# A change to a kernel

A Trainium2 kernel in raw Bass. Each change is traced through the code before it is run; then its result is given, and at the end why.

## The inputs

From the reference program:

~~~python
kernel_name = 'mk_hybrid_d1_jaxref_r8_f1da94'
~~~

The reference program's inputs, by name, type and shape:

~~~text
L0_attn_a_x: float32 [4, 512, 128]
L0_attn_a_qkv_w: float32 [128, 384]
L0_attn_a_qkv_b: float32 [384]
L0_attn_a_qn_scale: float32 [8]
L0_attn_a_qn_bias: float32 [8]
L0_attn_a_kn_scale: float32 [8]
L0_attn_a_kn_bias: float32 [8]
L0_attn_a_ttt_gate: float32 [128, 512]
L0_attn_a_ttt_val: float32 [128, 512]
L0_attn_a_ttt_proj: float32 [512, 128]
L0_attn_a_proj_w: float32 [128, 128]
L0_attn_a_proj_b: float32 [128]
L0_attn_b_g: float32 [1, 1, 128]
L0_attn_b_b: float32 [1, 1, 128]
L0_attn_b_w_qkv: float32 [128, 3072]
L0_attn_b_w_out: float32 [1024, 128]
L0_attn_b_b_out: float32 [128]
L0_ffn_We: float32 [8, 128, 128]
L0_ffn_be: float32 [8, 128]
L0_ffn_Wg: float32 [128, 8]
L0_ffn_bg: float32 [8]
~~~

## The kernel

This version passes the check below. Parts that the changes do not touch are left out, as marked.

~~~python
from contextlib import ExitStack
import concourse.bass as bass
from concourse import mybir
F32 = mybir.dt.float32
F32R = mybir.dt.float32r
BF16 = mybir.dt.bfloat16
ALU = mybir.AluOpType
ACT = mybir.ActivationFunctionType
AX = mybir.AxisListType
P = 128
BATCH, SEQ = 4, 512
TOK = BATCH * SEQ
NT = TOK // P
TPB = SEQ // P
QH, QD = 16, 8
HID = 4 * P
NC = HID // P
# ... lines 18 to 21 left out
HEADS, DH = 16, 64
NP = HEADS // 2
FRAME = 32
NE = 8
LN_EPS = 1e-5
NEG = -1e30
class Tile:
    def __init__(self, i, j, base=0):
        self.i, self.j, self.base = i, j, base
        self.ring = j % 2
    def done(self, n=1, k=1):
        return self.i * (2 * k) + (self.j * k + n + self.base * k)
    def cols(self, width=P):
        return bass.ds(self.i * (2 * width) + self.j * width, width)
    def number(self):
        return 2 * self.i + self.j if isinstance(self.i, int) else None
# ... lines 38 to 41 left out
def pipeline(e, *stages, count=NT):
    last = max(lag for lag, _ in stages)
    start = last + last % 2
    def turn(i, j, base):
        for lag, step in stages:
            if i is not None or 0 <= j - lag < count:
                step(Tile(0 if i is None else i, j - lag, base))
    def run(base=0):
        for s in range(start):
            turn(None, s, base)
        if start < count:
            with e.Fori(start // 2, count // 2) as i:
                for j in range(2):
                    turn(i, j, base)
        for s in range(max(start, count), count + last):
            turn(None, s, base)
    return run
class Chain:
    def __init__(self, e, sem, start=0):
        self.e, self.sem, self.n = e, sem, start
    def __call__(self, ins):
        ins.then_inc(self.sem, 1)
        self.n += 1
        self.e.wait_ge(self.sem, self.n)
        return self.n
def mm3(e, out, ah, al, bh, bl, start=True, stop=True):
    e.matmul(out, ah, bh, start=start, stop=False)
    e.matmul(out, ah, bl, start=False, stop=False)
    return e.matmul(out, al, bh, start=False, stop=stop)
class Kernel:
    def __init__(self, nc, ctx, args, out):
        self.nc, self.ctx = nc, ctx
        self.a, self.out = args, out
        sb, ps = self.sb, self.ps
        self.x = sb("x", [P, NT, P])
        self.ident = sb("ident", [P, P])
        self.ones = sb("ones", [P, P])
        self.mean = sb("mean", [P, NT])
        self.rstd = sb("rstd", [P, NT])
        self.stats = sb("stats", [P, NT, 6])
# ... lines 82 to 88 stand in the diff
        self.lng, self.lnb = sb("lng", [P, 1]), sb("lnb", [P, 1])
        self.s_late, self.s_bias, self.s_parts = self.sem("late"), self.sem("bias"), self.sem("parts")
        self.gradient_sems()
        self.schulz_sems()
    def first_attention_tensors(self, ctx):
        sb = lambda name, shape, dt=F32: ctx.enter_context(self.nc.sbuf_tensor(name, shape, dt))
        self.qkv = sb("qkv", [P, NT, 3 * P])
        self.qkT = sb("qkT", [P, 2, TOK])
        self.ssq = sb("ssq", [P, NT * 2 * QH])
        self.gv = sb("gv", [P, 2 * HID])
        self.gvh, self.gvl = sb("gvh", [P, 2 * HID], F32R), sb("gvl", [P, 2 * HID], F32R)
        self.proj, self.projT = sb("proj", [P, NC, P]), sb("projT", [P, HID])
        self.pTh, self.pTl = sb("pTh", [P, HID], F32R), sb("pTl", [P, HID], F32R)
        self.zeros = sb("zeros", [P, HID], BF16)
        self.be = sb("be", [P, NT, P])
        self.pw, self.pb = sb("proj_w", [P, P]), sb("proj_b", [P, 1, P])
        self.wqkv = sb("wqkv", [P, 3 * HEADS * DH])
    def sb(self, name, shape, dt=F32):
        return self.ctx.enter_context(self.nc.sbuf_tensor(name, shape, dt))
    def ps(self, name, shape, dt=F32):
        return self.ctx.enter_context(self.nc.psum_tensor(name, shape, dt))
    def sem(self, name):
        return self.ctx.enter_context(self.nc.semaphore(name))
    def take_stats(self, e, tile):
        return e.bn_stats(self.stats[:, bass.ds(tile, 1), :], self.x[:, bass.ds(tile, 1), :])
    def ln_vector(self, e, s_var, s_root, s_ln):
        st, w = self.stats, self.lnw
        c = Chain(e, s_ln)
        c(e.tensor_tensor(w[:, 0, :], st[:, :, 1], st[:, :, 4], ALU.subtract))
        c(e.tensor_tensor(w[:, 1, :], w[:, 0, :], w[:, 0, :], ALU.mult))
        c(e.tensor_tensor(w[:, 2, :], st[:, :, 2], st[:, :, 5], ALU.add))
        c(e.scalar_tensor_tensor(w[:, 3, :], w[:, 1, :], P / 4.0, w[:, 2, :], ALU.mult, ALU.add))
        c(e.tensor_scalar(w[:, 3, :], w[:, 3, :], 1.0 / P, LN_EPS, ALU.mult, ALU.add))
        e.sem_inc(s_var, 1)
        c(e.tensor_tensor(w[:, 0, :], st[:, :, 1], st[:, :, 4], ALU.add))
        c(e.tensor_scalar(self.mean[:, :], w[:, 0, :], 0.5, None, ALU.mult))
        e.wait_ge(s_root, 1)
        c(e.reciprocal(self.rstd[:, :], w[:, 1, :]))
        return c.n
    def ln_scalar(self, e, s_var, s_root):
        e.preload_act_table(ACT.Sqrt)
        e.wait_ge(s_var, 1)
        e.activation(self.lnw[:, 1, :], self.lnw[:, 3, :], ACT.Sqrt).then_inc(s_root, 1)
    def qkv_phase(self):
        nc, sem = self.nc, self.sem
        x, qkv, qkT, ident, ssq = self.x, self.qkv, self.qkT, self.ident, self.ssq
        s_x = [sem(f"p_x{g}") for g in range(BATCH)]
        s_w, s_unit, s_fast, s_cst = sem("p_w"), sem("p_unit"), sem("p_fast"), sem("p_cst")
        s_stat, s_var, s_root, s_ln, s_shift = (sem("p_" + n) for n in ("stat", "var", "root", "ln", "shift"))
        s_xn, s_xT, s_xTs, s_qkv, s_out, s_sq, s_ss, s_rt, s_gd, s_inv, s_m, s_s, s_b, s_T, s_e, s_k = (
            sem("p_" + n) for n in "xn xT xTs qkv out sq ss rt gd inv m s b T e k".split())
        s_pt, s_ptc, s_pre = sem("p_pt"), sem("p_ptc"), sem("p_pre")
        with ExitStack() as c:
            sb = lambda n, s, d=F32: c.enter_context(nc.sbuf_tensor("p_" + n + "_", s, d))
            ps = lambda n, s, d=F32: c.enter_context(nc.psum_tensor("p_" + n + "_", s, d))
            w, bias = sb("w", [P, 3 * P]), sb("bias", [P, 3 * P])
            scale, shift_ = sb("scale", [P, 2, QD]), sb("shift", [P, 2, QD])
            scale_all, shift_all = sb("scale_all", [P, 2 * P]), sb("shift_all", [P, 2 * P])
            xn, xTs = sb("xn", [P, 2, P]), sb("xTs", [P, 2, P])
# ... lines 148 to 152 left out
            psT = [ps(f"T{r}", [P, 2, P]) for r in range(2)]
            psP = ps("P", [P, NC, P])
            block = c.enter_context(nc.Block())
            xsrc = self.a["L0_attn_a_x"].rearrange("b (t p) d -> p (b t) d", p=P)
            row = lambda name: self.a[name].rearrange("(a n) -> a n", a=1)
# ... lines 158 to 172 left out
            def _(pool):
# ... lines 174 to 186 left out
                wide = lambda ap: ap.rearrange("p (a d) -> p a d", d=P)
# ... lines 188 to 206 left out
            def _(act):
# ... lines 208 to 213 left out
                def norm(t):
                    act.wait_ge(s_xT, t.done())
                    act.activation(xn[:, t.ring, :], x[:, tile(t), :].rearrange("p a d -> p (a d)"), ACT.Identity,
                                   bias=nmr[:, tile(t)], scale=self.rstd[:, tile(t)]).then_inc(s_xn, 1)
                def copy(t):
                    act.wait_ge(s_xT, t.done() + 2)
                    act.activation(xTs[:, t.ring, :], psX[t.ring][:, :], ACT.Copy).then_inc(s_xTs, 1)
# ... lines 221 to 227 left out
                def take(t):
                    act.wait_ge(s_T, t.done() + 2)
                    act.activation(qkT[:, :, t.cols()], psT[t.ring][:, :, :], ACT.Copy).then_inc(s_e, 1)
                def keep(t):
                    act.wait_ge(s_b, t.done() + 2)
                    act.activation(qkv[:, tile(t), P:2 * P], u[:, t.ring, P:2 * P], ACT.Copy).then_inc(s_k, 1)
# ... lines 234 to 251 left out
                def turn(t):
                    pe.wait_ge(s_b, t.done() + 2)
                    pe.wait_ge(s_e, t.done())
                    pe.transpose(psT[t.ring][:, 0, :], u[:, t.ring, 0:P], ident[:, :])
                    pe.transpose(psT[t.ring][:, 1, :], u[:, t.ring, P:2 * P], ident[:, :]).then_inc(s_T, 1)
# ... lines 257 to 294 left out
    def gradient_phase(self, step):
        nc, qkv, qkT, g = self.nc, self.qkv, self.qkT, self.g
        base = step * NT
        with ExitStack() as c:
# ... lines 299 to 317 left out
                    pool.sem_inc(g["sp"], 2)
# ... lines 319 to 326 left out
                    pool.tensor_tensor(sp_[:, t.ring, :], s_[:, t.ring, :], t1[:, t.ring, :], ALU.subtract).then_inc(g["sp"], 1)
# ... lines 328 to 358 left out
            def _(pe):
# ... lines 360 to 387 left out
                def turn_d(t):
                    pe.wait_ge(g["d"], t.done())
                    pe.transpose(dTp, d[:, t.ring, :], self.ident[:, :]).then_inc(g["DT"], 1)
                def back(t):
# ... lines 392 to 394 left out
                    mm3(pe, psD[:, :], dTh[:, t.ring, :], dTl[:, t.ring, :], self.pTh[:, :], self.pTl[:, :]).then_inc(g["DH"], 1)
                def add(n, src, ready):
# ... lines 397 to 410 left out
            def _(dve):
                if step == 0:
                    for n in ("sw", "dTl", "dg"):
                        dve.sem_inc(g[n], 1)
                    dve.sem_inc(g["du"], 2)
                def swish(t):
                    dve.wait_ge(g["sig"], t.done())
                    dve.wait_ge(g["du"], t.done())
                    dve.tensor_tensor(sw[:, t.ring, :], psG[:, :], s_[:, t.ring, :], ALU.mult).then_inc(g["sw"], 1)
                def hidden(t):
# ... lines 421 to 423 left out
                    dve.tensor_tensor(h[:, t.ring, :], sw[:, t.ring, :], u_[:, t.ring, :], ALU.mult).then_inc(g["h"], 1)
                def fall(t):
                    dve.scalar_tensor_tensor(t1[:, t.ring, :], s_[:, t.ring, :], 1.0, sw[:, t.ring, :],
                                             ALU.subtract, ALU.mult).then_inc(g["t1"], 1)
                def error(t):
                    dve.wait_ge(g["PR"], t.done())
                    dve.tensor_tensor(d[:, t.ring, :], pred, qkv[:, bass.ds(t.i * 2 + t.j, 1), 2 * P:3 * P],
                                      ALU.subtract).then_inc(g["d"], 1)
                def dT_low(t):
                    dve.wait_ge(g["dTh"], t.done())
                    dve.tensor_tensor(dTl[:, t.ring, :], dTp, dTh[:, t.ring, :].bitcast(F32), ALU.subtract).then_inc(g["dTl"], 1)
                def grad_val(t):
                    dve.wait_ge(g["DH"], t.done())
                    dve.tensor_tensor(du[:, t.ring, :], psD[:, :], sw[:, t.ring, :], ALU.mult).then_inc(g["du"], 1)
                def grad_gate(t):
                    dve.wait_ge(g["w1"], t.done() + 2)
                    dve.tensor_tensor(dg[:, t.ring, :], psD[:, :], w1[:, t.ring, :], ALU.mult).then_inc(g["dg"], 1)
                pipeline(dve, (1, swish), (2, error), (1, hidden), (2, dT_low), (1, fall), (2, grad_val), (2, grad_gate))(base)
    USED = ("xt", "x", "scaled", "p0", "t0", "a1", "p1", "q1", "xt2", "x2", "a2",
            "p2", "t2", "a3", "p3", "t3", "a4", "p4", "q4", "new", "newT")
    LATE_LOADS = 10 + NT
    def load_later_weights(self, sp):
        row = lambda name: self.a[name].rearrange("(a n) -> a n", a=1)
        loads = [
            (self.we[:, :].rearrange("d (e o) -> d e o", e=NE), self.a["L0_ffn_We"].rearrange("e d o -> d e o")),
# ... lines 449 to 455 stand in the diff
            (self.pw[:, :], self.a["L0_attn_a_proj_w"]),
            (self.pb[:, 0, :], row("L0_attn_a_proj_b").broadcast_to([P, P])),
        ]
        for dst, src in loads:
            sp.dma_start(dst, src).then_inc(self.s_late, 16)
        sp.wait_ge(self.s_bias, 1)
        for t in range(NT):
            sp.dma_start(self.be[t * NE:(t + 1) * NE, t, :], self.a["L0_ffn_be"]).then_inc(self.s_late, 16)
    def part_later_weights(self, pool):
        wide = lambda ap: ap.rearrange("p (a d) -> p a d", d=P)
        times = lambda ap, n=NE: ap[:, :].unsqueeze(1).broadcast_to([P, n, P])
        v = slice(2 * HEADS * DH, 3 * HEADS * DH)
        pool.wait_ge(self.s_late, 16 * self.LATE_LOADS)
        c = Chain(pool, self.s_parts)
        for src, high, low in ((self.we[:, :], self.weh[:, :], self.wel[:, :]),
# ... lines 471 to 476 stand in the diff
        self.parts_done = c.n
    def part_attention_weights(self, pool):
        wide = lambda ap: ap.rearrange("p (a d) -> p a d", d=P)
        qk = slice(0, 2 * HEADS * DH)
        c = Chain(pool, self.s_parts, self.parts_done)
        c(pool.tensor_tensor(wide(self.wh[:, qk]), wide(self.wqkv[:, qk]),
                             self.ones[:, :].unsqueeze(1).broadcast_to([P, 2 * NE, P]), ALU.mult))
        c(pool.tensor_tensor(self.wl[:, qk], self.wqkv[:, qk], self.wh[:, qk].bitcast(F32), ALU.subtract))
    def schulz_sems(self):
        self.used = [self.sem(f"ns_used{m}") for m in range(3)]
        self.made = [self.sem(f"ns_made{m}") for m in range(3)]
        self.s_trace, self.s_norm, self.s_root, self.s_rate, self.s_nsv = (
            self.sem("ns_" + n) for n in ("trace", "norm", "root", "rate", "v"))
        self.s_gh, self.s_ph, self.s_lo = self.sem("ns_gh"), self.sem("ns_ph"), self.sem("ns_lo")
    def schulz_phase(self, step):
        nc, acc, ident = self.nc, self.acc, self.ident
        used, made = self.used, self.made
        def after(m, name):
            names = self.USED[:len(self.USED) - (m < 2)]
            return step * len(names) + names.index(name) + 1
        def result(m, name):
            names = [n for n in self.USED[:len(self.USED) - (m < 2)] if n not in ("xt", "scaled")]
            return step * len(names) + names.index(name) + 1
        with ExitStack() as c:
            sb = lambda n, s, d=F32: c.enter_context(nc.sbuf_tensor(f"n{step}_{n}", s, d))
            XT, X, XT2, X2 = (sb(n, [P, 3, NC, P]) for n in ("XT", "X", "XT2", "X2"))
            A, T1, T, Q = (sb(n, [P, 3, P]) for n in ("A", "T1", "T", "Q"))
            Pm = sb("P", [P, 2, 3, P])
# ... lines 505 to 511 left out
            def _(pool):
                if step == TTT_STEPS - 1:
                    self.part_later_weights(pool)
                for m in range(2):
                    half = slice(m * HID, (m + 1) * HID)
                    pool.wait_ge(self.s_gh, 2 * step + m + 1)
                    pool.tensor_tensor(self.gvl[:, half], self.gv[:, half], self.gvh[:, half].bitcast(F32),
                                       ALU.subtract).then_inc(self.s_lo, 1)
            @block.tensor
            def _(pe):
# ... lines 522 to 525 left out
                def square(k):
                    for m in range(3):
                        pe.wait_ge(used[m], after(m, f"a{k}" if k else "scaled"))
                        pe.matmul(small[m][:, 1, :], A[:, m, :], A[:, m, :], start=True, stop=True).then_inc(made[m], 1)
                def times_a(k, with_q=False):
                    for m in range(3):
# ... lines 532 to 534 left out
                        pe.matmul(small[m][:, 2, :], Pm[:, k % 2, m, :], A[:, m, :], start=True, stop=True).then_inc(made[m], 1)
# ... lines 536 to 583 left out
            def _(act):
                def copy(m, dst, src, name):
                    if name != "xt":
                        act.wait_ge(made[m], result(m, name))
                    act.activation(dst, src, ACT.Copy).then_inc(used[m], 1)
# ... lines 589 to 609 left out
                for m in range(2):
                    act.wait_ge(used[m], after(m, "new"))
                    half = slice(m * HID, (m + 1) * HID)
# ... lines 613 to 673 left out
    def query_phase(self):
        nc, sem, x, qkT = self.nc, self.sem, self.x, self.qkT
        names = "pw pwc qh ql gu sig sw h o xb x".split()
        q = {n: sem("q_" + n) for n in names}
        with ExitStack() as c:
            sb = lambda n, s, d=F32: c.enter_context(nc.sbuf_tensor("q_" + n + "_", s, d))
            ps = lambda n, s, d=F32: c.enter_context(nc.psum_tensor("q_" + n + "_", s, d))
# ... lines 681 to 686 left out
            rows = lambda b: x[:, b.cols(TPB), :]
            chunked = lambda lag, step: [(lag, lambda b, n=n: step(b, n)) for n in range(NC)]
            @block.gpsimd
            def _(pool):
                def add_bias(b):
                    pool.tensor_tensor(rows(b), rows(b), self.pb[:, :, :].broadcast_to([P, TPB, P]), ALU.add).then_inc(q["xb"], 1)
# ... lines 693 to 695 left out
            def _(act):
                act.preload_act_table(ACT.Sigmoid)
                act.sem_inc(q["gu"], 2 * NC)
                def high(b):
                    act.wait_ge(q["gu"], b.done(0, NC) + NC)
                    act.activation(qh[:, b.ring, :], qkT[:, 0, b.cols(SEQ)], ACT.Copy).then_inc(q["qh"], 1)
# ... lines 702 to 705 left out
                def fold(b):
                    if b.number() == 0:
                        act.wait_ge(q["pw"], 1)
                        act.activation(pw[:, :, :], psW[:, :, :], ACT.Copy).then_inc(q["pwc"], 1)
                pipeline(act, (0, high), (0, fold), *chunked(1, sigmoid), count=BATCH)()
            @block.tensor
            def _(pe):
# ... lines 713 to 715 left out
                def gate_up(b, n):
# ... lines 717 to 719 left out
                    for half, ps_ in ((0, psG), (1, psU)):
                        cols = slice(half * HID + n * P, half * HID + n * P + P)
# ... lines 722 to 737 left out
            def _(dve):
                dve.sem_inc(q["sw"], 2)
                dve.sem_inc(q["h"], 2)
                dve.sem_inc(q["x"], 1)
                def low(b):
                    dve.wait_ge(q["qh"], b.done())
                    dve.tensor_tensor(ql[:, b.ring, :], qkT[:, 0, b.cols(SEQ)], qh[:, b.ring, :].bitcast(F32),
                                      ALU.subtract).then_inc(q["ql"], 1)
                def swish(b, n):
                    dve.wait_ge(q["sig"], b.done(n + 1, NC))
                    dve.wait_ge(q["h"], b.done(n + 1, NC))
                    dve.tensor_tensor(sw[:, n % 2, :], psG[:, n % 2, :], sg[:, n % 2, :], ALU.mult).then_inc(q["sw"], 1)
                def hidden(b, n):
                    dve.wait_ge(q["sw"], b.done(n + 1, NC) + 2)
                    if n == 0 and b.number() not in (0, 1):
                        dve.wait_ge(q["o"], b.done(NC, NC) - 2 * NC)
                    dve.tensor_tensor(hT[:, b.ring, n, :], psU[:, n % 2, :], sw[:, n % 2, :], ALU.mult).then_inc(q["h"], 1)
                def add(b):
                    dve.wait_ge(q["o"], b.done(NC, NC))
                    dve.wait_ge(q["xb"], b.done())
                    dve.tensor_tensor(rows(b), rows(b), psO[:, :, :], ALU.add).then_inc(q["x"], 1)
                def stats(b):
                    dve.wait_ge(q["x"], b.done() + 1)
                    for n in range(TPB):
                        self.take_stats(dve, b.i * (2 * TPB) + b.j * TPB + n)
                stages = []
                for a, b in zip(chunked(1, swish), chunked(1, hidden)):
                    stages += [a, b]
                pipeline(dve, (0, low), *stages, (2, add), (2, stats), count=BATCH)()
    def moe_phase(self, nth):
        nc, x, ident = self.nc, self.x, self.ident
        own = []
        def sem(n):
# ... lines 771 to 805 stand in the diff
            def _(pool):
# ... lines 807 to 990 stand in the diff
    PAIRS = BATCH * NP
    GROUPS = ((3,), (2,), (1, 0))
    NG = len(GROUPS)
    FIRST_BLOCK = {3: 0, 2: 4, 1: 7, 0: 9}
    BLOCKS = 10
    class Group:
        def __init__(self, n):
            self.n = n
            self.pair, self.g = divmod(n, Kernel.NG)
            self.b, self.p = divmod(self.pair, NP)
            self.par = self.pair % 2
            self.tiles = Kernel.GROUPS[self.g]
            self.blocks = slice(Kernel.FIRST_BLOCK[self.tiles[0]] * P,
                                (Kernel.FIRST_BLOCK[self.tiles[-1]] + self.tiles[-1] + 1) * P)
# ... lines 1005 to 1007 left out
        def heads(self):
            for h in range(2):
                for r, qt in enumerate(self.tiles):
                    first = Kernel.FIRST_BLOCK[qt] * P
                    yield h, qt, slice(first, first + (qt + 1) * P), (0, 2, 4)[self.g] + h * len(self.tiles) + r
    def attention_phase(self):
        nc, x, ident = self.nc, self.x, self.ident
        names = ("var root ln cst xn xb xT xa xh xl pq pk pv po qe ke ve oe S mx ex rs ns TA TB eA eB PV oT res").split()
        t = {n: self.sem("t_" + n) for n in names}
        Group = self.Group
        with ExitStack() as c:
            sb = lambda n, s, d=F32: c.enter_context(nc.sbuf_tensor("t_" + n + "_", s, d))
            ps = lambda n, s, d=F32: c.enter_context(nc.psum_tensor("t_" + n + "_", s, d))
            wh, wl, wout, bout, lng, lnb = self.wh, self.wl, self.wout, self.bout, self.lng, self.lnb
            mask = sb("mask", [P, SEQ])
            xn, xT = sb("xn", [P, TPB, P]), sb("xT", [P, SEQ])
            xh, xl = sb("xh", [P, 2, SEQ], F32R), sb("xl", [P, 2, SEQ], F32R)
# ... lines 1025 to 1030 left out
            psS, psT, psO, psP = ps("S", [P, 3, 512]), ps("T", [P, 2, 512]), ps("O", [P, 512]), ps("P", [P, 2, 512])
            block = c.enter_context(nc.Block())
            flat = lambda ap: ap.rearrange("p a d -> p (a d)")
            LT, LV = 3, 4
            N = self.PAIRS * self.NG
            STEPS = N + LV
            def at(n, lag):
# ... lines 1038 to 1050 left out
            for pair in range(self.PAIRS):
                if pair + 1 < self.PAIRS:
                    uses += [("q", pair + 1), ("k", pair + 1)]
                if values(pair):
                    b, half, n = values(pair)
# ... lines 1056 to 1064 left out
            def bank(kind, n):
# ... lines 1066 to 1072 left out
            def _(pool):
# ... lines 1074 to 1077 left out
                def add_bias(b):
                    pool.wait_ge(t["xn"], b + 1)
                    rows = x[:, b * TPB:(b + 1) * TPB, :]
                    pool.tensor_tensor(rows, rows, bout[:, :, :].broadcast_to([P, TPB, P]), ALU.add).then_inc(t["xb"], 1)
# ... lines 1082 to 1095 left out
            def _(act):
# ... lines 1097 to 1106 left out
                def exps(G):
                    for k, (h, qt, cols, n) in enumerate(G.heads()):
                        act.wait_ge(t["mx"], G.op0 + k + 1)
                        act.activation(pr[:, G.par, h, cols], pr[:, G.par, h, cols], ACT.Exp, bias=nmin[:, G.par, n:n + 1],
                                       scale=-1.0, accum_out=rsum[:, G.par, n:n + 1]).then_inc(t["ex"], 1)
# ... lines 1112 to 1116 left out
                for s in range(STEPS):
                    G, T = at(s, 0), at(s, LT)
# ... lines 1119 to 1127 left out
            def _(pe):
# ... lines 1129 to 1134 left out
                def project(pair, kind, first, done):
                    b, p = divmod(pair, NP)
                    cols = slice(first + p * P, first + p * P + P)
# ... lines 1138 to 1164 left out
                def turn(G):
                    for h, done, free in ((0, t["TA"], t["eA"]), (1, t["TB"], t["eB"])):
                        pe.wait_ge(t["ns"], 2 * G.n + h + 1)
                        if G.n:
                            pe.wait_ge(free, G.n)
                        for k in range(0, G.width, P):
                            at_ = G.blocks.start + k
                            last = pe.transpose(psT[:, h, k:k + P], pr[:, G.par, h, at_:at_ + P], ident[:, :])
                        last.then_inc(done, 1)
                def weigh(G):
                    pe.wait_ge(t["eA"], G.n + 1)
                    pe.wait_ge(t["eB"], G.n + 1)
                    if G.g == 0:
                        pe.wait_ge(t["ve"], G.b * 8 + (G.p // TPB) * TPB + TPB)
                        if G.pair:
                            pe.wait_ge(t["oT"], G.pair)
                    for qt in G.tiles:
                        for n in range(qt + 1):
                            for h in range(2):
                                d = slice(h * DH, h * DH + DH)
                                at_ = (self.FIRST_BLOCK[qt] + n) * P
                                last = pe.matmul(psO[d, qt * P:qt * P + P], v[:, G.b % 2, n, G.p * P + h * DH:G.p * P + h * DH + DH],
                                                 pT[:, G.par, h, at_:at_ + P], start=(n == 0), stop=(n == qt))
                    if G.g == 2:
                        last.then_inc(t["PV"], 1)
# ... lines 1190 to 1202 left out
                for s in range(STEPS):
                    G, T, O = at(s, 0), at(s, LT), at(s, LV)
# ... lines 1205 to 1225 left out
            def _(dve):
# ... lines 1227 to 1237 left out
                    dve.tensor_tensor(xl[:, b % 2, :], xT[:, :], xh[:, b % 2, :].bitcast(F32), ALU.subtract).then_inc(t["xl"], 1)
# ... lines 1239 to 1270 left out
                def stats(r):
                    dve.wait_ge(t["res"], r + 1)
                    self.take_stats(dve, r)
# ... lines 1274 to 1279 left out
                for s in range(STEPS):
                    G, R, T, O = at(s, 0), at(s, 1), at(s, LT), at(s, LV + 1)
# ... lines 1282 to 1319 left out
                k.acc = sums.enter_context(nc.psum_tensor("acc", [P, 3, NC, P], F32))
# ... lines 1321 to 1349 left out
~~~

## The check

Each version is built for the chip and then run in the instruction-level simulator with its race detector on. The run must end, and the outputs must be finite and agree with the reference within bounds. A version can fail by a data race, a semaphore race, a deadlock, NaN or inf, wrong values, a read of memory that it has not written, or a refusal by the build. The simulator fills memory that was never written with NaN and refuses most reads of bytes that still belong to an earlier tile.

## Change 1, to the kernel above

~~~diff
--- before.py
+++ after.py
@@ -82,7 +82,8 @@
         self.lnw = sb("lnw", [P, 4, NT])
         self.we = sb("we", [P, NE * P])
         self.weh, self.wel = sb("weh", [P, NE * P], F32R), sb("wel", [P, NE * P], F32R)
-        self.wg, self.bg = sb("wg", [P, NE]), sb("bg", [NE, 1])
+        self.wg, self.bg = sb("wg", [P, NE]), sb("bg", [P, 1, NE])
+        self.wgh, self.wgl = sb("wgh", [P, NE], F32R), sb("wgl", [P, NE], F32R)
         self.beh, self.bel = sb("beh", [P, NT * P], F32R), sb("bel", [P, NT * P], F32R)
         self.wh, self.wl = sb("wh", [P, 3 * HEADS * DH], F32R), sb("wl", [P, 3 * HEADS * DH], F32R)
         self.wout, self.bout = sb("wout", [P, NP, P]), sb("bout", [P, 1, P])
@@ -449,7 +450,7 @@
             (self.wqkv[:, :], self.a["L0_attn_b_w_qkv"]),
             (self.wout[:, :, :], self.a["L0_attn_b_w_out"].rearrange("(n p) d -> p n d", p=P)),
             (self.wg[:, :], self.a["L0_ffn_Wg"]),
-            (self.bg[:, :], self.a["L0_ffn_bg"].rearrange("(n a) -> n a", a=1)),
+            (self.bg[:, 0, :], row("L0_ffn_bg").broadcast_to([P, NE])),
             (self.bout[:, 0, :], row("L0_attn_b_b_out").broadcast_to([P, P])),
             (self.lng[:, :], self.a["L0_attn_b_g"].rearrange("a b d -> d (a b)")),
             (self.lnb[:, :], self.a["L0_attn_b_b"].rearrange("a b d -> d (a b)")),
@@ -471,6 +472,8 @@
                                (self.wqkv[:, v], self.wh[:, v], self.wl[:, v])):
             c(pool.tensor_tensor(wide(high), wide(src), times(self.ones), ALU.mult))
             c(pool.tensor_tensor(low, src, high.bitcast(F32), ALU.subtract))
+        c(pool.tensor_tensor(self.wgh[:, :], self.wg[:, :], self.ones[:, 0:NE], ALU.mult))
+        c(pool.tensor_tensor(self.wgl[:, :], self.wg[:, :], self.wgh[:, :].bitcast(F32), ALU.subtract))
         be = self.be[:, :, :].rearrange("p t d -> p (t d)")
         c(pool.tensor_tensor(wide(self.beh[:, :]), self.be[:, :, :], times(self.ones, NT), ALU.mult))
         c(pool.tensor_tensor(self.bel[:, :], be, self.beh[:, :].bitcast(F32), ALU.subtract))
@@ -771,35 +774,44 @@
             own.append(nc.alloc_semaphore(f"m{nth}_{n}"))
             return own[-1]
         s_var, s_root, s_ln = sem("var"), sem("root"), sem("ln")
-        s_xn, s_xT, s_xTs, s_keep, s_L, s_l = (sem(n) for n in ("xn", "xT", "xTs", "keep", "L", "l"))
-        s_sh, s_e, s_c, s_wT, s_wTs, s_B, s_xb = (sem(n) for n in ("sh", "e", "c", "wT", "wTs", "B", "xb"))
-        s_hi, s_lo, s_E, s_y, s_z, s_z2, s_z3, s_x, s_out = (sem(n) for n in ("hi", "lo", "E", "y", "z", "z2", "z3", "x", "out"))
-        s_prio, s_w, s_lT, s_lTs = sem("prio"), sem("w"), sem("lT"), sem("lTs")
-        ACT_E = 4
+        s_xn, s_xT, s_xh, s_xl, s_L, s_lg, s_sh, s_e, s_c = (sem(n) for n in "xn xT xh xl L lg sh e c".split())
+        s_prio, s_wT, s_wh, s_wl, s_B, s_xb = (sem(n) for n in "prio wT wh wl B xb".split())
+        s_E, s_y, s_a, s_z, s_x, s_out = (sem(n) for n in "E y a z x out".split())
+        ON_DVE = 5
+        LATER = (0, 1, 0, 1, 1)
+        ORDER = (1, 0, 3, 2, 4)
         with ExitStack() as c:
             sb = lambda n, s, d=F32: c.enter_context(nc.sbuf_tensor(f"m{nth}_{n}_", s, d))
             ps = lambda n, s, d=F32: c.enter_context(nc.psum_tensor(f"m{nth}_{n}_", s, d))
-            weh, wel, wg, bg, beh, bel = self.weh, self.wel, self.wg, self.bg, self.beh, self.bel
-            xn, xTs, xnT = sb("xn", [P, 2, TPB, P]), sb("xTs", [P, 2, SEQ]), sb("xnT", [P, TOK])
+            weh, wel, beh, bel, wgh, wgl = self.weh, self.wel, self.beh, self.bel, self.wgh, self.wgl
+            xn = sb("xn", [P, 2, TPB, P])
+            xh, xl = sb("xh", [P, TOK], F32R), sb("xl", [P, TOK], F32R)
             prio, logit, gate, gate2, eq, sel, sel2, wt = (sb(n, [P, NT, NE]) for n in
                                                            ("prio", "logit", "gate", "gate2", "eq", "sel", "sel2", "wt"))
             m1, m2, pm, tot, rtot = (sb(n, [P, NT]) for n in ("m1", "m2", "pm", "tot", "rtot"))
-            lTs = sb("lTs", [NE, 2, SEQ])
             wTh, wTl = sb("wTh", [P, P], F32R), sb("wTl", [P, P], F32R)
-            xh, xl = sb("xh", [P, 2, P], F32R), sb("xl", [P, 2, P], F32R)
-            y, z, z2, z3 = sb("y", [P, 2, NE * P]), sb("z", [P, 2, 4 * P]), sb("z2", [P, 2, 2 * P]), sb("z3", [P, 2, P])
-            psT, psL = ps("T", [P, 2, 512]), ps("L", [P, 2, 512])
-            psE = ps("E", [P, 2, NE * P])
+            y, z = sb("y", [P, 4, (NE - ON_DVE) * P]), sb("z", [P, 4, P])
+            a, b = sb("a", [P, 4, P]), sb("b", [P, 4, P])
+            psAll = ps("A", [P, 8, 512])
+            psT, psL = psAll[:, 0:2, :], psAll[:, 2:4, :]
             block = c.enter_context(nc.Block())
-            tile = lambda t: bass.ds(t.i * 2 + t.j, 1)
-            FIRST = [Tile(0, j) for j in range(2)]
-            later = lambda step: lambda t: None if t.number() in (0, 1) else step(t)
+            banks = (psT[:, 1, :], psL[:, 0, :], psL[:, 1, :], psT[:, 0, :])
+            block_of = lambda g: slice(g * SEQ, g * SEQ + SEQ)
+            tile_of = lambda t: slice(t * P, t * P + P)
+            weight = lambda t, e: wt[:, t, e:e + 1]
+            def experts_of(t, first, count=1):
+                at = (4, 6, 0, 2)[t % 4] + first * P // 512
+                return psAll[:, at, first * P % 512:first * P % 512 + count * P]
+            def sums(t, e):
+                turn = t + LATER[e]
+                here = [k for k in ORDER if 0 <= turn - LATER[k] < NT]
+                return (ON_DVE * turn - 3 if turn else 0) + here.index(e) + 1
             @block.sync
             def _(sp):
                 if nth == 1:
                     dst = self.out.rearrange("b (t p) d -> p (b t) d", p=P)
                     for g in range(BATCH):
-                        sp.wait_ge(s_x, (g + 1) * TPB + 2)
+                        sp.wait_ge(s_x, (g + 1) * TPB)
                         sp.dma_start(dst[:, g * TPB:(g + 1) * TPB, :], x[:, g * TPB:(g + 1) * TPB, :]).then_inc(s_out, 16)
                     sp.wait_ge(s_out, 16 * BATCH)
             @block.gpsimd
@@ -807,184 +819,155 @@
                 for n in range(NE):
                     last = pool.memset(prio[:, :, n:n + 1], float(NE - n))
                 last.then_inc(s_prio, 1)
-                pool.sem_inc(s_keep, 2)
-                def keep(g):
-                    pool.wait_ge(s_xTs, g.done())
-                    split = lambda ap: ap.rearrange("p (t d) -> p t d", d=P)
-                    pool.tensor_tensor(split(xnT[:, g.cols(SEQ)]), split(xTs[:, g.ring, :]),
-                                       self.ones[:, :].unsqueeze(1).broadcast_to([P, TPB, P]), ALU.mult).then_inc(s_keep, 1)
-                pipeline(pool, (0, keep), count=BATCH)()
-                def add_half(t):
-                    pool.wait_ge(s_y, t.done() + 2)
-                    pool.wait_ge(s_w, t.done() + 2)
-                    pool.wait_ge(s_z2, t.done())
-                    pool.tensor_tensor(z[:, t.ring, :], y[:, t.ring, 0:4 * P], y[:, t.ring, 4 * P:8 * P], ALU.add).then_inc(s_z, 1)
-                def low(t):
-                    pool.wait_ge(s_hi, t.done())
-                    pool.tensor_tensor(xl[:, t.ring, :], xnT[:, t.cols()], xh[:, t.ring, :].bitcast(F32), ALU.subtract).then_inc(s_lo, 1)
-                pool.sem_inc(s_z, 2)
-                pipeline(pool, (0, low), (2, add_half))()
+                def close(t):
+                    pool.wait_ge(s_a, sums(t, 4))
+                    pool.tensor_tensor(x[:, t, :], a[:, t % 4, :], b[:, t % 4, :], ALU.add).then_inc(s_x, 1)
+                for t in range(NT):
+                    r = t % 4
+                    if t > 1:
+                        close(t - 2)
+                    pool.wait_ge(s_y, t + 1)
+                    if t > 3:
+                        pool.wait_ge(s_a, sums(t - 4, 1))
+                    pool.tensor_tensor(z[:, r, :], y[:, r, 0:P], y[:, r, P:2 * P], ALU.add).then_inc(s_z, 1)
+                    pool.wait_ge(s_z, 2 * t + 1)
+                    pool.tensor_tensor(z[:, r, :], z[:, r, :], y[:, r, 2 * P:3 * P], ALU.add).then_inc(s_z, 1)
+                close(NT - 2)
+                close(NT - 1)
             @block.scalar
             def _(act):
                 self.ln_scalar(act, s_var, s_root)
-                def copy(t):
-                    act.wait_ge(s_xT, t.done() + 2)
-                    act.wait_ge(s_keep, t.done())
-                    act.wait_ge(s_lT, t.done())
-                    act.activation(xTs[:, t.ring, :], psT[:, t.ring, :], ACT.Copy).then_inc(s_xTs, 1)
-                def take_logits(g):
-                    act.wait_ge(s_lT, g.done() + 2)
-                    act.wait_ge(s_L, g.done())
-                    act.activation(lTs[:, g.ring, :], psL[0:NE, g.ring, :], ACT.Identity, bias=bg[:, :]).then_inc(s_lTs, 1)
-                act.sem_inc(s_lT, 2)
-                act.sem_inc(s_L, 2)
-                act.sem_inc(s_lTs, 2)
-                pipeline(act, (0, copy), (1, take_logits), count=BATCH)()
-                def high(t):
-                    act.wait_ge(s_E, t.done())
-                    act.activation(xh[:, t.ring, :], xnT[:, t.cols()], ACT.Copy).then_inc(s_hi, 1)
-                act.sem_inc(s_E, 2)
-                act.sem_inc(s_w, 2)
+                for g in range(BATCH):
+                    act.wait_ge(s_xT, g + 1)
+                    act.activation(xh[:, block_of(g)], psT[:, g % 2, :], ACT.Copy).then_inc(s_xh, 1)
                 act.preload_act_table(ACT.Exp)
-                act.wait_ge(s_keep, 1 + 2)
-                for t in FIRST:
-                    high(t)
                 act.wait_ge(s_sh, 1)
                 act.activation(gate[:, :, :], logit[:, :, :], ACT.Exp).then_inc(s_e, 1)
-                act.wait_ge(s_keep, BATCH + 2)
-                def weights_high(t):
-                    if t.number() == 0:
-                        act.wait_ge(s_wT, 1)
-                        act.activation(wTh[:, :], psT[:, 0, 0:P], ACT.Copy).then_inc(s_wTs, 1)
-                def weigh_last(t):
-                    act.wait_ge(s_E, t.done() + 2)
-                    act.wait_ge(s_z, t.done())
-                    for n in range(NE - ACT_E, NE):
-                        cols = slice(n * P, n * P + P)
-                        last = act.activation(y[:, t.ring, cols], psE[:, t.ring, cols], ACT.Copy,
-                                              scale=wt[:, tile(t), n:n + 1].rearrange("p a e -> p (a e)"))
-                    last.then_inc(s_w, 1)
-                pipeline(act, (0, later(high)), (1, weights_high), (2, weigh_last))()
+                act.wait_ge(s_wT, 1)
+                act.activation(wTh[:, :], psT[:, 0, 0:P], ACT.Copy).then_inc(s_wh, 1)
+                for t in range(NT):
+                    act.wait_ge(s_E, t + 1)
+                    if t > 3:
+                        act.wait_ge(s_z, 2 * t - 6)
+                    for k in range(NE - ON_DVE):
+                        e = ON_DVE + k
+                        last = act.activation(y[:, t % 4, tile_of(k)], experts_of(t, e), ACT.Copy, scale=weight(t, e))
+                    last.then_inc(s_y, 1)
             @block.tensor
             def _(pe):
-                def turn(t):
-                    pe.wait_ge(s_xn, t.done())
-                    if t.number() not in (0, 1):
-                        pe.wait_ge(s_xTs, t.done(-1))
+                def turn(g):
+                    pe.wait_ge(s_xn, g + 1)
+                    if g > 1:
+                        pe.wait_ge(s_xl, g - 1)
                     for n in range(TPB):
-                        last = pe.transpose(psT[:, t.ring, n * P:n * P + P], xn[:, t.ring, n, :], ident[:, :])
+                        last = pe.transpose(psT[:, g % 2, tile_of(n)], xn[:, g % 2, n, :], ident[:, :])
                     last.then_inc(s_xT, 1)
                 def logits(g):
-                    pe.wait_ge(s_xTs, g.done())
-                    pe.wait_ge(s_lTs, g.done())
-                    pe.matmul(psL[0:NE, g.ring, :], wg[:, :], xTs[:, g.ring, :], start=True, stop=True).then_inc(s_lT, 1)
-                def turn_logits(g):
-                    pe.wait_ge(s_lTs, g.done() + 2)
-                    pe.wait_ge(s_l, g.done())
-                    for n in range(TPB):
-                        last = pe.transpose(psE[:, g.ring, n * NE:n * NE + NE], lTs[:, g.ring, n * P:n * P + P], ident[0:NE, 0:NE])
-                    last.then_inc(s_L, 1)
-                def weights(t):
-                    if t.number() == 0:
-                        pe.wait_ge(s_c, 1)
-                        pe.transpose(psT[:, 0, 0:P], wt[:, :, :].rearrange("p t e -> p (t e)"), ident[:, :]).then_inc(s_wT, 1)
-                        pe.wait_ge(s_wTs, 2)
-                        for n, bank in enumerate((psT[:, 1, :], psL[:, 0, :], psL[:, 1, :], psT[:, 0, :])):
-                            cols = slice(n * SEQ, n * SEQ + SEQ)
-                            last = mm3(pe, bank, wTh[:, :], wTl[:, :], beh[:, cols], bel[:, cols])
-                        last.then_inc(s_B, 1)
-                pipeline(pe, (0, turn), (1, logits), (2, turn_logits), count=BATCH)()
-                pe.wait_ge(s_l, BATCH + 2)
+                    pe.wait_ge(s_xl, g + 1)
+                    for t in range(g * TPB, (g + 1) * TPB):
+                        last = mm3(pe, psL[:, 0, t * NE:t * NE + NE], xh[:, tile_of(t)], xl[:, tile_of(t)], wgh[:, :], wgl[:, :])
+                    if g == BATCH - 1:
+                        last.then_inc(s_L, 1)
                 def experts(t):
-                    pe.wait_ge(s_lo, t.done())
-                    pe.wait_ge(s_y, t.done())
-                    pe.wait_ge(s_w, t.done())
+                    if t > 3:
+                        pe.wait_ge(s_y, t - 3)
+                        pe.wait_ge(s_a, sums(t - 4, 4))
+                    elif t > 1:
+                        pe.wait_ge(s_xb, BATCH)
                     for half in range(2):
                         cols = slice(half * 512, half * 512 + 512)
-                        last = mm3(pe, psE[:, t.ring, cols], xh[:, t.ring, :], xl[:, t.ring, :], weh[:, cols], wel[:, cols])
+                        last = mm3(pe, experts_of(t, 4 * half, 4), xh[:, tile_of(t)], xl[:, tile_of(t)], weh[:, cols], wel[:, cols])
                     last.then_inc(s_E, 1)
-                pipeline(pe, (0, experts), (1, weights))()
+                def biases():
+                    pe.wait_ge(s_c, 1)
+                    pe.transpose(psT[:, 0, 0:P], wt[:, :, :].rearrange("p t e -> p (t e)"), ident[:, :]).then_inc(s_wT, 1)
+                    pe.wait_ge(s_wl, 1)
+                    for n, bank in enumerate(banks):
+                        mm3(pe, bank, wTh[:, :], wTl[:, :], beh[:, block_of(n)], bel[:, block_of(n)]).then_inc(s_B, 1)
+                turn(0)
+                for g in range(BATCH):
+                    if g + 1 < BATCH:
+                        turn(g + 1)
+                    logits(g)
+                experts(0)
+                experts(1)
+                biases()
+                for t in range(2, NT):
+                    experts(t)
             @block.vector
             def _(dve):
-                n = self.ln_vector(dve, s_var, s_root, s_ln)
-                dve.sem_inc(s_xT, 2)
-                dve.sem_inc(s_l, 2)
-                dve.sem_inc(s_y, 2)
-                def norm(t):
-                    dve.wait_ge(s_xT, t.done())
+                n_ln = self.ln_vector(dve, s_var, s_root, s_ln)
+                def norm(g):
+                    if g > 1:
+                        dve.wait_ge(s_xT, g - 1)
                     for n in range(TPB):
-                        r = bass.ds(t.i * (2 * TPB) + t.j * TPB + n, 1)
-                        last = dve.tensor_scalar(xn[:, t.ring, n, :], x[:, r, :].rearrange("p a d -> p (a d)"), self.mean[:, r],
-                                                 self.rstd[:, r], ALU.subtract, ALU.mult)
+                        r = g * TPB + n
+                        last = dve.tensor_scalar(xn[:, g % 2, n, :], x[:, r, :], self.mean[:, r:r + 1], self.rstd[:, r:r + 1],
+                                                 ALU.subtract, ALU.mult)
                     last.then_inc(s_xn, 1)
-                def keep_logits(g):
-                    dve.wait_ge(s_L, g.done() + 2)
-                    dve.tensor_copy(logit[:, bass.ds(g.i * (2 * TPB) + g.j * TPB, TPB), :],
-                                    psE[:, g.ring, 0:TPB * NE].rearrange("p (t e) -> p t e", e=NE)).then_inc(s_l, 1)
-                pipeline(dve, (0, norm), (3, keep_logits), count=BATCH)()
+                def low(g):
+                    dve.wait_ge(s_xh, g + 1)
+                    dve.tensor_tensor(xl[:, block_of(g)], psT[:, g % 2, :], xh[:, block_of(g)].bitcast(F32),
+                                      ALU.subtract).then_inc(s_xl, 1)
+                norm(0)
+                for g in range(BATCH):
+                    if g + 1 < BATCH:
+                        norm(g + 1)
+                    low(g)
                 wide = lambda ap: ap[:, :].unsqueeze(2).broadcast_to([P, NT, NE])
-                g = Chain(dve, s_ln, n)
-                dve.wait_ge(s_l, BATCH + 2)
-                g(dve.tensor_reduce(m1[:, :], logit[:, :, :], AX.X, ALU.max))
+                chain = Chain(dve, s_ln, n_ln)
+                dve.wait_ge(s_L, 1)
+                chain(dve.tensor_tensor(logit[:, :, :], psL[:, 0, 0:NT * NE].rearrange("p (t e) -> p t e", e=NE),
+                                        self.bg[:, :, :].broadcast_to([P, NT, NE]), ALU.add))
+                chain(dve.tensor_reduce(m1[:, :], logit[:, :, :], AX.X, ALU.max))
                 dve.tensor_tensor(logit[:, :, :], logit[:, :, :], wide(m1), ALU.subtract).then_inc(s_sh, 1)
+                dve.wait_ge(s_prio, 1)
                 dve.wait_ge(s_e, 1)
-                g(dve.tensor_reduce(tot[:, :], gate[:, :, :], AX.X, ALU.add))
-                g(dve.reciprocal(rtot[:, :], tot[:, :]))
-                g(dve.tensor_tensor(gate[:, :, :], gate[:, :, :], wide(rtot), ALU.mult))
-                dve.wait_ge(s_prio, 1)
                 def best(m, src, chosen):
-                    g(dve.tensor_reduce(m[:, :], src[:, :, :], AX.X, ALU.max))
-                    g(dve.tensor_tensor(eq[:, :, :], src[:, :, :], wide(m), ALU.is_equal))
-                    g(dve.tensor_tensor(eq[:, :, :], eq[:, :, :], prio[:, :, :], ALU.mult))
-                    g(dve.tensor_reduce(pm[:, :], eq[:, :, :], AX.X, ALU.max))
-                    g(dve.tensor_tensor(chosen[:, :, :], eq[:, :, :], wide(pm), ALU.is_equal))
+                    chain(dve.tensor_reduce(m[:, :], src[:, :, :], AX.X, ALU.max))
+                    chain(dve.tensor_tensor(eq[:, :, :], src[:, :, :], wide(m), ALU.is_equal))
+                    chain(dve.tensor_tensor(eq[:, :, :], eq[:, :, :], prio[:, :, :], ALU.mult))
+                    chain(dve.tensor_reduce(pm[:, :], eq[:, :, :], AX.X, ALU.max))
+                    chain(dve.tensor_tensor(chosen[:, :, :], eq[:, :, :], wide(pm), ALU.is_equal))
                 best(m1, gate, sel)
-                g(dve.scalar_tensor_tensor(gate2[:, :, :], sel[:, :, :], -2.0, gate[:, :, :], ALU.mult, ALU.add))
+                chain(dve.scalar_tensor_tensor(gate2[:, :, :], sel[:, :, :], -2.0, gate[:, :, :], ALU.mult, ALU.add))
                 best(m2, gate2, sel2)
-                g(dve.tensor_tensor(tot[:, :], m1[:, :], m2[:, :], ALU.add))
-                g(dve.reciprocal(rtot[:, :], tot[:, :]))
-                g(dve.tensor_tensor(sel[:, :, :], sel[:, :, :], sel2[:, :, :], ALU.add))
-                g(dve.tensor_tensor(sel[:, :, :], sel[:, :, :], gate[:, :, :], ALU.mult))
+                chain(dve.tensor_tensor(tot[:, :], m1[:, :], m2[:, :], ALU.add))
+                chain(dve.reciprocal(rtot[:, :], tot[:, :]))
+                chain(dve.tensor_tensor(sel[:, :, :], sel[:, :, :], sel2[:, :, :], ALU.add))
+                chain(dve.tensor_tensor(sel[:, :, :], sel[:, :, :], gate[:, :, :], ALU.mult))
                 dve.tensor_tensor(wt[:, :, :], sel[:, :, :], wide(rtot), ALU.mult).then_inc(s_c, 1)
-                dve.wait_ge(s_c, 1)
-                dve.sem_inc(s_z2, 2)
-                dve.sem_inc(s_z3, 2)
-                dve.sem_inc(s_x, 2)
-                def add_bias(t):
-                    if t.number() == 0:
-                        dve.wait_ge(s_wTs, 1)
-                        dve.tensor_tensor(wTl[:, :], psT[:, 0, 0:P], wTh[:, :].bitcast(F32), ALU.subtract).then_inc(s_wTs, 1)
-                    if t.number() == 2:
-                        dve.wait_ge(s_B, 1)
-                        for n, bank in enumerate((psT[:, 1, :], psL[:, 0, :], psL[:, 1, :], psT[:, 0, :])):
-                            rows = x[:, n * TPB:(n + 1) * TPB, :].rearrange("p t d -> p (t d)")
-                            last = dve.tensor_tensor(rows, bank, rows, ALU.add)
-                        last.then_inc(s_xb, 1)
-                def weigh(t):
-                    dve.wait_ge(s_E, t.done() + 2)
-                    dve.wait_ge(s_z, t.done())
-                    first, cols = NE - ACT_E, slice(0, (NE - ACT_E) * P)
-                    dve.tensor_tensor(y[:, t.ring, cols].rearrange("p (e o) -> p e o", o=P),
-                                      psE[:, t.ring, cols].rearrange("p (e o) -> p e o", o=P),
-                                      wt[:, tile(t), 0:first].rearrange("p a e -> p (a e)").unsqueeze(2).broadcast_to([P, first, P]),
-                                      ALU.mult).then_inc(s_y, 1)
-                def add_quarter(t):
-                    dve.wait_ge(s_z, t.done() + 2)
-                    dve.wait_ge(s_z3, t.done())
-                    dve.tensor_tensor(z2[:, t.ring, :], z[:, t.ring, 0:2 * P], z[:, t.ring, 2 * P:4 * P], ALU.add).then_inc(s_z2, 1)
-                def add_eighth(t):
-                    dve.wait_ge(s_z2, t.done() + 2)
-                    dve.wait_ge(s_x, t.done())
-                    dve.tensor_tensor(z3[:, t.ring, :], z2[:, t.ring, 0:P], z2[:, t.ring, P:2 * P], ALU.add).then_inc(s_z3, 1)
-                def add_x(t):
-                    dve.wait_ge(s_z3, t.done() + 2)
-                    dve.wait_ge(s_xb, 1)
-                    dve.tensor_tensor(x[:, tile(t), :], x[:, tile(t), :], z3[:, t.ring, :], ALU.add).then_inc(s_x, 1)
+                dve.wait_ge(s_wh, 1)
+                dve.tensor_tensor(wTl[:, :], psT[:, 0, 0:P], wTh[:, :].bitcast(F32), ALU.subtract).then_inc(s_wl, 1)
+                for n, bank in enumerate(banks):
+                    rows = x[:, n * TPB:(n + 1) * TPB, :].rearrange("p t d -> p (t d)")
+                    dve.wait_ge(s_B, n + 1)
+                    dve.tensor_tensor(rows, bank, rows, ALU.add).then_inc(s_xb, 1)
                 def stats(t):
-                    dve.wait_ge(s_x, t.done() + 2)
-                    self.take_stats(dve, t.i * 2 + t.j)
-                last = ((6, stats),) if nth == 0 else ()
-                pipeline(dve, (2, weigh), (1, add_bias), (3, add_quarter), (4, add_eighth), (5, add_x), *last)()
+                    dve.wait_ge(s_x, t + 1)
+                    self.take_stats(dve, t)
+                def take(t, e):
+                    if e == 0:
+                        dve.wait_ge(s_E, t + 1)
+                        dve.wait_ge(s_xb, t // TPB + 1)
+                        if t > 3:
+                            dve.wait_ge(s_x, t - 3)
+                    if e == 1:
+                        dve.wait_ge(s_z, 2 * t + 2)
+                    if e > 1:
+                        dve.wait_ge(s_a, sums(t, (0, 1, 3)[e - 2]))
+                    acc = (a, b)[LATER[e]][:, t % 4, :]
+                    so_far = (x[:, t, :], z[:, t % 4, :])[e] if e < 2 else acc
+                    dve.scalar_tensor_tensor(acc, experts_of(t, e), weight(t, e), so_far, ALU.mult, ALU.add).then_inc(s_a, 1)
+                for t in range(NT + 1):
+                    for e in ORDER:
+                        if 0 <= t - LATER[e] < NT:
+                            take(t - LATER[e], e)
+                    if nth == 0 and t > 3:
+                        stats(t - 4)
+                if nth == 0:
+                    for t in range(NT - 3, NT):
+                        stats(t)
         if nth == 0:
             nc.clear_and_free_semaphores(own)
             nc.all_engine_barrier()
~~~

### Trace

1. The diff, in order.
- Constructor: `bg` goes from `[NE, 1]` to `[P, 1, NE]`; `wgh` and `wgl` (`[P, NE]`, F32R) are new.
- `load_later_weights`: the `bg` load becomes a row broadcast to `[P, NE]`.
- `part_later_weights`: two chain steps write `wgh` and `wgl`.
- `moe_phase` setup: new semaphore set, `xh`/`xl` over all tokens, `y`, `z`, `a`, `b` with 4 slots, one `psAll` of 8 banks, helpers `experts_of` and `sums`.
- Sync: wait loses its `+ 2`.
- Pool: `keep`, `low`, `add_half` go; z sums and `close` come.
- Scalar: `xh` copies, Exp, `wTh`, and experts 5 to 7 into `y`.
- Tensor: transposes, split logits, experts, biases, all unrolled.
- Vector: norm, `low`, top-2, bias adds, experts 0 to 4 accumulated in `a` and `b`.

2. Weights. The load list keeps its length, so `LATE_LOADS = 10 + NT` still matches. `row("L0_ffn_bg").broadcast_to([P, NE])` gives [128, 8] for `bg[:, 0, :]`. `wgh` is written by `self.wg * ones[:, 0:NE]`, then `wgl` reads it; each goes through `c(...)`, which waits for the increment. `parts_done = c.n` takes in the two extra counts, and `part_attention_weights` starts its Chain there. Any other wait on `s_parts` is in left-out lines. Pool has finished both writes before it leaves `part_later_weights`, in an earlier phase than the MoE. They are F32R outputs written by a compute engine, like `beh`.

3. Space. Old MoE buffers that go or change size: `xTs` 4 KiB, `xnT` 8, `lTs` 4, `xh`/`xl` 2, `y` 8, `z`, `z2`, `z3` 7: 33 KiB. New: `xh` and `xl` 16, `y` 4·384·4 = 6, `z`, `a`, `b` 6: 28 KiB. The persistent growth is about 100 bytes. PSUM was 2+2+4 banks and is now `[P, 8, 512]`, again 8. Semaphores: 3+9+6+6 = 24 against 29.

4. Front half. `norm(0)`, `norm(1)` fill both `xn` slots; `norm(2)` waits `s_xT >= 1`, so `turn(0)` has read slot 0. `turn(2)` waits `s_xl >= 1`: `low(0)` has read bank 0, and `low(0)` itself waited `s_xh >= 1`, so the scalar copy is over too. Scalar and Vector thus never read the bank together. `logits(g)` waits `s_xl >= g + 1`. Is there a circle? Vector runs norm(0), norm(1), low(0), norm(2), low(1); PE runs turn(0), turn(1), logits(0), turn(2). low(0) needs xh(0), which needs turn(0); norm(2) needs turn(0). For g=3, low(3) needs turn(3), which needs s_xn 4 and s_xl 2. No circle.

5. Logits in one bank: 16 groups of three matmuls write columns `t*NE` to `t*NE + 8` of bank 2, each with a start. Does a later start spoil earlier groups? The Trainium skill's PSUM page says it clears bits and not data, and each group has ended before the next begins on PE. The columns survive. Output is [128 tokens, 8], matching `"p (t e) -> p t e"`. Matmuls complete in order, so `s_L` on the last covers all.

6. Selection. Dividing the gates by their total is gone: gate is exp(l − max). The final weight is gate/(m1+m2), in which the total cancels. `gate2 = -2·sel + gate` turns the best, 1, into −1. `m1` is overwritten by `best` after `s_e`, which follows `s_sh`, hence after the subtract read it. The old `dve.wait_ge(s_c, 1)` is removed: who orders DVE's own reads of `wt`? PE waits `s_c`, scalar waits `s_wT`, DVE waits `s_wh`; that chain closes it.

7. Biases. The PE transpose reuses bank 0, last read by low(2), and PE has already seen `s_xl >= 4`. Scalar reads it, then DVE after `s_wh`, then `s_wl` lets PE write banks 1, 2, 3, 0. Bank 2's logits were read before `s_c`. Each bank has its own `s_B` count and DVE waits `n + 1`. `experts(2)` and `experts(3)` take banks 0/1 and 2/3 and wait `s_xb >= BATCH`. `experts(0)`, `experts(1)` use banks 4 to 7, untouched before.

8. `sums`. Turn 0 runs e = 0, 2: two increments. Each later turn runs 1, 0, 3, 2, 4. Before turn k there are 2 + 5(k−1) = 5k − 3. sums(0,0)=1, sums(0,1): turn 1, base 2, index 0, gives 3; sums(0,4)=7. Turn 16 runs 1, 3, 4: base 77, sums(15,4)=80; total 2+75+3 = 80. The formula agrees at both ends.

9. Expert banks shared by engines. Expert 4 is column 0:128 of a tile's second bank, while scalar reads experts 5 to 7 in that same bank. Can the two collide, as the Trainium skill's PSUM page forbids even for two reads? In turn t+1 DVE first does take(t,1), which waits `s_z >= 2t + 2`. Pool's sums for t wait `s_y >= t + 1`, set by scalar's last read of that bank. take(t,4) follows on the same queue. Experts 0 to 3 are in the first bank, from which scalar reads no expert. PE returns for t = 4 after `s_y >= 1` and `s_a >= 7`, which covers both readers.

10. Slot reuse, t = 6, slot 2. Scalar writes `y` after `s_z >= 6`, both sums of tile 2. Pool writes `z` after `s_a >= sums(2,1)` = 5·3−3+1 = 13, its reader. take(6,0) writes `a` after `s_x >= 3`, close(2) done; take(6,1) on `b` follows on the queue. Pool's second add waits `s_z >= 2t + 1`. take(t,2) waits sums(t,0), take(t,3) waits sums(t,1), take(t,4) waits sums(t,3): each read-after-write on DVE has a wait.

11. Deadlock in the main loop. take(6,0) needs close(2), in Pool's trip 4, which needs sums(2,4), end of turn 3. Trip 3's z needs scalar tile 3, which needs PE tile 3. PE tile 6 needs sums(2,4). Every dependence goes to an earlier turn. At the end close(15) waits 80, reached without it; stats cover 0 to 12 in turns 4 to 16, then 13 to 15 after the loop.

12. Rest. `close` writes x after take(t,0) read it (sums(t,4) is later); the output DMA waits `(g+1)*TPB` tiles and the preload of 2 is gone from `s_x`, so the count matches. `scalar_tensor_tensor` has one PSUM tensor and one SBUF tensor, with a [P,1] scalar; Pool touches no PSUM. Each new semaphore has a single producing engine, apart from the DMA one, which is waited on only for the total.

13. Precision: the logits become a three-term split product like the expert products; only a near tie could flip an expert.

14. Forecast: the riskiest access is DVE's read of expert 4 beside scalar's reads of experts 5 to 7 in one bank; `dve.wait_ge(s_z, 2 * t + 2)` closes it. No fault was found; a pass is expected, with residual risk in the left-out `s_parts` waits and near ties.

Verdict before the run: it passes the check (chance of passing: 87 in 100).

### Result

The version passed the check. It also gave the right result on a Trainium2 chip.

## Why change 1 passed

A near version failed with a data race:

~~~text
PsumBankConflict: PSUM bank conflict (core 0): DVE READ(m0_A_) and the earlier Activation READ(m0_A_) both use PSUM bank 5, partitions 0-31, and nothing orders them: the earlier instruction is Activation instruction #356 and engine DVE is only synchronized with Activation instructions through #353.
Prior Instruction I-3347 : ACT Activation out=[dt.float32@m0_y__set+256:[[1536, 128], [1, 128]]] in=[dt.float32@m0_A__set+2944:[[4096, 128], [1, 128]], 0, dt.float32@m0_wt__set+7:[[128, 128], [1, 1]], 0] func=ActivationFunctionType.Copy  update:S[m0_y]++1
[cut]
~~~

From that version to this one (the hunks that bear on the fault; 2 others are left out):

~~~diff
--- before.py
+++ after.py
@@ -779,4 +779,6 @@
         s_E, s_y, s_a, s_z, s_x, s_out = (sem(n) for n in "E y a z x out".split())
         ON_DVE = 5
+        LATER = (0, 1, 0, 1, 1)
+        ORDER = (1, 0, 3, 2, 4)
         with ExitStack() as c:
             sb = lambda n, s, d=F32: c.enter_context(nc.sbuf_tensor(f"m{nth}_{n}_", s, d))
@@ -801,9 +803,8 @@
                 at = (4, 6, 0, 2)[t % 4] + first * P // 512
                 return psAll[:, at, first * P % 512:first * P % 512 + count * P]
-            def sums(t, k):
-                if t == 0 and k % 2 == 0:
-                    return k // 2 + 1
-                turn = t + k % 2
-                return 3 + 5 * (turn - 1) + ((k // 2 + 1) if turn == NT else k + 1)
+            def sums(t, e):
+                turn = t + LATER[e]
+                here = [k for k in ORDER if 0 <= turn - LATER[k] < NT]
+                return (ON_DVE * turn - 3 if turn else 0) + here.index(e) + 1
             @block.sync
             def _(sp):
@@ -955,12 +956,12 @@
                         dve.wait_ge(s_z, 2 * t + 2)
                     if e > 1:
-                        dve.wait_ge(s_a, sums(t, e - 2))
-                    acc = (a, b)[e % 2][:, t % 4, :]
+                        dve.wait_ge(s_a, sums(t, (0, 1, 3)[e - 2]))
+                    acc = (a, b)[LATER[e]][:, t % 4, :]
                     so_far = (x[:, t, :], z[:, t % 4, :])[e] if e < 2 else acc
                     dve.scalar_tensor_tensor(acc, experts_of(t, e), weight(t, e), so_far, ALU.mult, ALU.add).then_inc(s_a, 1)
                 for t in range(NT + 1):
-                    for e in range(ON_DVE):
-                        if 0 <= t - e % 2 < NT:
-                            take(t - e % 2, e)
+                    for e in ORDER:
+                        if 0 <= t - LATER[e] < NT:
+                            take(t - LATER[e], e)
                     if nth == 0 and t > 3:
                         stats(t - 4)
~~~

Experts 4 to 7 of a tile share one PSUM bank: `experts_of` puts tile 0's in bank 5. Scalar reads experts 5 to 7 there and DVE reads expert 4. The Trainium skill's PSUM page says two engines on one bank and quadrant collide, reads included; the message applies the same rule.

`LATER` moves expert 4 to the next turn, and `ORDER` puts expert 1 first there. So `take(t, 4)` follows `dve.wait_ge(s_z, 2 * t + 2)`. Pool's sums need `s_y >= t + 1`, which scalar's last read of that bank raises.

The near version ran `for e in range(ON_DVE)` with `t - e % 2`, so expert 4 ran in turn t. In turn 0 its only waits were on `s_E`, `s_xb` and `s_a`, none of which orders scalar's reads. The message names the scalar side: `m0_A__set+2944` is 5·512 + 384, bank 5, expert 7; `m0_wt__set+7` is tile 0, expert 7. DVE is "only synchronized with Activation instructions through #353", three before #356, which fits tile 0's three PSUM reads that fill `y` still being open. The DVE instruction is not named; `take(0, 4)` is likely. The near version on a chip is not run.

The trace in hindsight. The forecast was right. Step 9 decided it: it named expert 4 beside experts 5 to 7 and closed the pair with the `s_z` wait, the fault that the near version shows.

Step 11 is false in "Every dependence goes to an earlier turn": `take(t, 2)` waits for `sums(t, 0)`, and `take(t, 3)` for `sums(t, 1)`, each of the same turn, earlier on DVE's queue. No cycle follows.

Step 12 is false in "Each new semaphore has a single producing engine": `s_lg` has no increment and no wait in the printed code. It is harmless.

The counts 3, 7, 13 and 80 recount correctly, as do 33 and 28 KiB and 24 against 29 semaphores. Step 2's `s_parts` doubt rested on left-out lines and step 13's near tie on a guess; the pass settles both for the check's inputs.

To carry over. When a change splits one PSUM bank's columns between ScalarE and VectorE readers, find for each tile the wait that orders one engine's reads after the other's, even though both only read. Recheck it whenever the order of the turns changes.
